# A change to a kernel

A Trainium2 kernel in raw Bass for eight cores. Each change is traced through the code before it is run; then its result is given, and at the end why.

## The inputs

From the reference program:

~~~python
kernel_name = 'mk_adaln_d1_jaxref_1024_ee6137'
def setup_inputs(seed: int = 0):
    np.random.seed(seed)
    _w = jnp.asarray
    def _L0_attn_setup():
        import math
        import jax, jax.numpy as jnp
        import numpy as np
        EMB = 1024
        HEADS = 16
        HEAD_DIM = EMB // HEADS
        def _srms_norm(x, eps=1e-12):
            dtype = x.dtype
            xf = x.astype(jnp.float32)
            scale = 1.0 / math.sqrt(x.shape[-1])
            n = jnp.linalg.norm(xf * scale, axis=-1, keepdims=True)
            return (xf / jnp.maximum(n, eps)).astype(dtype)
        key = jax.random.key(seed)
        ks = jax.random.split(key, 6)
        b, l = (4, 4096)
        x = jax.random.normal(ks[0], (b, l, EMB), dtype=jnp.float32)
        std = math.sqrt(2.0 / (EMB + EMB))
        Wq = jax.random.normal(ks[1], (EMB, EMB), dtype=jnp.float32) * std
        Wk = jax.random.normal(ks[2], (EMB, EMB), dtype=jnp.float32) * std
        Wv = jax.random.normal(ks[3], (EMB, EMB), dtype=jnp.float32) * std
        Wu = jax.random.normal(ks[4], (EMB, EMB), dtype=jnp.float32) * std
        Wo = jax.random.normal(ks[5], (EMB, EMB), dtype=jnp.float32) * std
        return {'x': x, 'Wq': Wq, 'Wk': Wk, 'Wv': Wv, 'Wu': Wu, 'Wo': Wo}
    _L0_attn_in = _L0_attn_setup()
    def _L0_ffn_setup():
        import jax, jax.numpy as jnp
        import numpy as np
        QMAX = 127.0
        EPS = 1e-08
        def _quantize_per_token(x):
            amax = jnp.clip(jnp.max(jnp.abs(x), axis=-1, keepdims=True), EPS, None)
            scale = amax / QMAX
            x_q = jnp.clip(jnp.round(x / scale), -128, 127)
            return (x_q, scale)
        def _quantize_per_channel(w):
            amax = jnp.clip(jnp.max(jnp.abs(w), axis=-1, keepdims=True), EPS, None)
            scale = amax / QMAX
            w_q = jnp.clip(jnp.round(w / scale), -128, 127)
            return (w_q, scale)
        key = jax.random.key(seed)
        k1, k2, k3 = jax.random.split(key, 3)
        B, S, DIN, DOUT = (8, 4096, 1024, 1024)
        x = jax.random.normal(k1, (B, S, DIN), dtype=jnp.float32)
        weight = jax.random.normal(k2, (DOUT, DIN), dtype=jnp.float32) * 0.02
        bias = jax.random.normal(k3, (DOUT,), dtype=jnp.float32)
        return {'x': x, 'weight': weight, 'bias': bias}
    _L0_ffn_in = _L0_ffn_setup()
    _L0_c = _w((lambda *s: np.random.randn(*s).astype(np.float32) * 0.05)(8, 1024))
    _L0_wmod = _w((lambda *s: np.random.randn(*s).astype(np.float32) * 0.05)(1024, 6 * 1024) * (1024 ** -0.5))
    _d = {
        "L0_attn_x": _L0_attn_in["x"],
        "L0_attn_Wq": _L0_attn_in["Wq"],
        "L0_attn_Wk": _L0_attn_in["Wk"],
        "L0_attn_Wv": _L0_attn_in["Wv"],
        "L0_attn_Wu": _L0_attn_in["Wu"],
        "L0_attn_Wo": _L0_attn_in["Wo"],
        "L0_ffn_weight": _L0_ffn_in["weight"],
        "L0_ffn_bias": _L0_ffn_in["bias"],
        "L0_c": _L0_c,
        "L0_wmod": _L0_wmod,
    }
    _x0 = _d["L0_attn_x"]
    _d["L0_attn_x"] = jax.random.normal(jax.random.fold_in(jax.random.key(seed), 1), (8, 2048, 1024), dtype=_x0.dtype)
    del _x0
    return _d
~~~

## The kernel

This version passes the check below.

~~~python
import math
import numpy as np
import concourse.bass as bass
import concourse.mybir as mybir
from concourse.bass_utils import run_bass_kernel_spmd
F32 = mybir.dt.float32
BF16 = mybir.dt.bfloat16
F16 = mybir.dt.float16
AF = mybir.ActivationFunctionType
ALU = mybir.AluOpType
AX = mybir.AxisListType.X
D = 1024
T = 2048
NT = 4
NG = 16
NC = 8
HALF = 1536.0
UP = 1024.0
XR = 5
SR = 3
class Queue:
    def __init__(self, nc, name):
        self.sem = nc.alloc_semaphore("s_" + name)
        self.items = []
        self.n = 0
    def do(self, fn, *after, inc=True):
        self.items.append(([t for t in after if t is not None], fn, self.sem if inc else None, 1))
        if inc:
            self.n += 1
        return (self.sem, self.n)
    def dma(self, slot, out, in_, *after, add=False):
        slot.n += 16
        how = {"accum_op": ALU.add} if add else {}
        self.items.append(([t for t in after if t is not None],
                           lambda e: e.dma_start(out=out, in_=in_, **how), slot.sem, 16))
        return (slot.sem, slot.n)
    def emit(self, eng):
        seen = {}
        for after, fn, sem, step in self.items:
            need = {}
            for s, v in after:
                if v > need.get(s.name, (s, 0))[1]:
                    need[s.name] = (s, v)
            for s, v in need.values():
                if v > seen.get(s.name, 0):
                    eng.wait_ge(s, v)
                    seen[s.name] = v
            if fn is None:
                continue
            ins = fn(eng)
            if sem is not None:
                ins.then_inc(sem, step)
class Slot:
    def __init__(self, nc, name):
        self.sem = nc.alloc_semaphore("d_" + name)
        self.n = 0
def build_nc():
    nc = bass.Bass("TRN2", target_bir_lowering=False,
                   detect_race_conditions=False)
    def dram(name, shape, dt=F32, kind="ExternalInput"):
        return nc.dram_tensor(name, shape, dt, kind=kind)
    d_x = dram("x_tm", [T, D])
    d_w = {w: dram(w, [128, 2, NC, 512]) for w in ("wv", "wq", "wu")}
    d_w["wk"] = dram("wk", [128, NC, D])
    d_wo = dram("wo", [128, NC, D])
    d_fw = dram("ffn_w", [128, NC, D])
    d_fb = dram("ffn_b", [128, NC])
    d_cr = dram("c_row", [1, D])
    d_wa = dram("wmod_a", [128, NC, 2 * D])
    d_wb = dram("wmod_b", [128, 4, NC, D])
    d_rows = dram("rows", [6, D], kind="Internal")
    d_idb = dram("ident_bf", [128, 128], BF16)
    d_idh = dram("ident_h", [128, 128], F16)
    d_blk = dram("blocks_bf", [128, 128], BF16)
    d_out = dram("out_tm", [T, D], kind="ExternalOutput")
    BASE, CAP = 17440, 229368
    size = {F32: 4, BF16: 2, F16: 2}
    cur = [BASE]
    def sb(name, shape, dt=F32, at=None):
        nbytes = int(np.prod(shape[1:])) * size[dt]
        off = cur[0] if at is None else at
        if at is None:
            cur[0] = off + ((nbytes + 31) // 32) * 32
        assert off + nbytes <= CAP, f"SBUF overflow: {name} {off + nbytes - CAP}"
        return nc.alloc_sbuf_tensor_at(name, list(shape), dt, offset=off)
    h1_at = cur[0]
    h1 = sb("h1", [128, NT, NC, 512], BF16)
    wk_at = cur[0]
    wk = sb("wk_s", [128, NC, D], BF16)
    wv_at = cur[0]
    wv = sb("wv_s", [128, 2, NC, 512], BF16)
    wq_at = cur[0]
    wq = sb("wq_s", [128, 2, NC, 512], BF16)
    wu = sb("wu_s", [128, 2, NC, 512], BF16)
    wo = sb("wo_s", [128, NC, D], BF16)
    stage_at = cur[0]
    stage = [sb(f"stage{j}", [128, 2048]) for j in range(SR)]
    silr = sb("silr", [128, D])
    row_g = sb("row_g", [128, D])
    row_cb = sb("row_cb", [128, D])
    row_sb = sb("row_sb", [128, D])
    row_gbb = sb("row_gbb", [128, D])
    xr = [sb(f"xr{j}", [128, D]) for j in range(XR)]
    tmp_at = cur[0]
    xh = [sb(f"xh{j}", [128, D], BF16) for j in range(4)]
    kT = [sb(f"kT{j}", [128, D], BF16) for j in range(4)]
    vT = [sb(f"vT{j}", [128, D], BF16) for j in range(4)]
    tmp_end = cur[0]
    wa = [sb(f"wa{j}", [128, 2048], at=wq_at + 8192 * j) for j in range(NC)]
    xe = {g: sb(f"xe{g}", [128, D], at=h1_at + 16384 + 4096 * (g - 5)) for g in (5, 6, 7)}
    kT1 = [sb(f"kT1{j}", [128, D], BF16, at=h1_at + 24576 + 2048 * j) for j in range(4)]
    c_row = sb("c_row", [1, D], at=tmp_at)
    id_b = sb("id_b", [128, 128], BF16)
    id_h = sb("id_h", [128, 128], F16)
    blk = sb("blk", [128, 128], BF16)
    bias_c = sb("bias_c", [128, NC])
    on_f = sb("on_f", [1, 128])
    mod_c = [sb(f"mod_c{v}", [128, NC]) for v in range(4)]
    id_f = sb("id_f", [128, 128])
    ws_t = sb("ws_t", [NC, 128])
    warm = sb("warm", [128, 1])
    sgn_c = sb("sgn_c", [128, NC])
    abs_c = sb("abs_c", [128, NC])
    gbb_c = sb("gbb_c", [128, NC])
    sa_c = sb("sa_c", [128, NC])
    ca_c = sb("ca_c", [128, NC])
    ca1 = sb("ca1", [128, NC])
    ws_c = sb("ws_c", [128, NC])
    wm_c = sb("wm_c", [128, NC])
    wr_c = sb("wr_c", [128, NC])
    cst = sb("cst", [128, 4])
    halfc, nhalf, mhalf, upc = (cst[:, j:j + 1] for j in range(4))
    bn6 = [sb(f"bn6_{j}", [128, 12]) for j in range(4)]
    mv = [sb(f"mv{j}", [128, 2]) for j in range(4)]
    rt = [sb(f"rt{j}", [128, 1]) for j in range(4)]
    nmr = [sb(f"nmr{j}", [128, 1]) for j in range(4)]
    b6 = [sb(f"b6_{j}", [128, 12]) for j in range(2)]
    m2 = [sb(f"m2_{j}", [128, 2]) for j in range(2)]
    s2 = [sb(f"s2_{j}", [128, 2]) for j in range(2)]
    sq = [sb(f"sq_{j}", [128, 1]) for j in range(2)]
    nm = [sb(f"nm_{j}", [128, 1]) for j in range(2)]
    ve = [sb(f"ve{j}", [128, 1]) for j in range(2)]
    r2 = [sb(f"r2_{j}", [128, 1]) for j in range(2)]
    am = [sb(f"am{j}", [128, 1]) for j in range(2)]
    xs = [sb(f"xs{j}", [128, 1]) for j in range(4)]
    rs = [sb(f"rs{j}", [128, 1]) for j in range(2)]
    kv_bd = sb("kv_bd", [128, NC, 128], BF16)
    fq = sb("fq", [128, NC, D], BF16, at=wk_at)
    q_s = sb("q_s", [128, NC, 512], BF16, at=wv_at)
    u_s = [sb("u_s0", [128, NC, 512], BF16, at=wv_at + 8192),
           sb("u_s1", [128, NC, 512], BF16, at=tmp_at + 8192)]
    wi = [sb(f"wi{j}", [128, D], F16, at=tmp_at + 2048 * j) for j in range(8)]
    xq = [sb(f"xq{j}", [128, D], F16, at=stage_at + 16384 + 2048 * j) for j in range(2)]
    xqT = [sb(f"xqT{j}", [128, NC, 128], BF16, at=stage_at + 20480 + 2048 * j) for j in range(2)]
    osq = [sb(f"osq{j}", [128, 512], BF16, at=tmp_at + 16384 + 1024 * j) for j in range(2)]
    rn = [sb(f"rn{j}", [128, 512], F32, at=tmp_at + 18432 + 2048 * j) for j in range(2)]
    scr = sb("scr", [128, D], BF16, at=tmp_at + 22528)
    assert tmp_at + 24576 <= tmp_end
    h2 = [sb(f"h2_{j}", [128, D], F32, at=stage_at + 4096 * j) for j in range(4)]
    pb = [nc.alloc_psum_tensor(f"pb{i}", [128, 512], F32) for i in range(8)]
    def bank16(i, dt=BF16):
        return pb[i][:].bitcast(dt)
    PE, DVE, ACT, POOL, SP = (Queue(nc, n) for n in ("pe", "dve", "act", "pool", "sp"))
    sl_x = {POOL: [Slot(nc, f"x{j}") for j in range(XR)],
            SP: [Slot(nc, f"xb{j}") for j in range(XR)]}
    sl_f = [Slot(nc, f"fill{j}") for j in range(NT)]
    sl_o = [Slot(nc, f"o{j}") for j in range(XR)]
    sl_y = [Slot(nc, f"y{j}") for j in range(4)]
    sl_z = [Slot(nc, f"z{j}") for j in range(2)]
    sl_s = [Slot(nc, f"st{j}") for j in range(SR)]
    sl_a = [Slot(nc, f"a{j}") for j in range(NC)]
    sl_w = {(w, hf): Slot(nc, f"{w}{hf}") for w in ("wv", "wq", "wu") for hf in range(2)}
    sl_e = {g: Slot(nc, f"xe{g}") for g in (5, 6, 7)}
    sl_k8 = [Slot(nc, f"wk{dc}") for dc in range(NC)]
    sl_c = Slot(nc, "const")
    sl_r = Slot(nc, "crow")
    sl_p = [Slot(nc, f"put{k}") for k in range(6)]
    sl_g = [Slot(nc, f"get{k}") for k in range(6)]
    x_tok = {}
    x_free = {}
    def xbuf(g):
        return xe[g] if g in xe else xr[g % XR]
    def x_prev(g):
        return g - 2 * XR if g - XR in xe else g - XR
    def load_x(q, key, g, after):
        s = key % XR
        if key in xe:
            x_tok[key] = q.dma(sl_e[key], xe[key][:], bass.AP(d_x, g * 128 * D, [[D, 128], [1, D]]), *after)
            return
        x_tok[key] = q.dma(sl_x[q][s], xr[s][:],
                           bass.AP(d_x, g * 128 * D, [[D, 128], [1, D]]), *after)
    w_tok = {}
    def load_wk(dc):
        w_tok["wk", dc] = POOL.dma(sl_k8[dc], wk[:, dc], bass.AP(d_w["wk"], dc * D, [[NC * D, 128], [1, D]]))
    def load_w(w, dst, hf, *after):
        w_tok[w, hf] = POOL.dma(sl_w[w, hf], dst[:, hf],
                                bass.AP(d_w[w], hf * NC * 512,
                                        [[2 * NC * 512, 128], [512, NC], [1, 512]]), *after)
    st_tok = {}
    st_free = {}
    wa_free = {}
    stream = ([(d_wb, (v * NC + 2 * c) * D, 4 * NC * D) for v in range(3) for c in range(4)]
              + [(d_wo, 2 * c * D, NC * D) for c in range(4)]
              + [(d_wb, (3 * NC + 2 * c) * D, 4 * NC * D) for c in range(4)]
              + [(d_fw, 2 * c * D, NC * D) for c in range(4)])
    AT = {"ga": 0, "sb": 4, "cb": 8, "wo": 12, "gb": 16, "ffn": 20}
    def load_stage(n, *after):
        if n < len(stream):
            src, off, row = stream[n]
            st_tok[n] = SP.dma(sl_s[n % SR], stage[n % SR][:], bass.AP(src, off, [[row, 128], [1, 2048]]),
                               st_free.get(n - SR), wa_free[NC - 1], *after)
    def staged(n, t):
        st_free[n] = t
        load_stage(n + SR)
    t_cr = SP.dma(sl_r, c_row[:], d_cr.ap())
    wa_tok = {}
    first = {0: (0, 1), 1: (2, 3), 2: (4, 5), 3: (6,), 4: (7,)}
    for dc in range(NC):
        for g in first.get(dc, ()):
            load_x(SP, g, g, ())
        wa_tok[dc] = SP.dma(sl_a[dc], wa[dc][:],
                            bass.AP(d_wa, dc * 2 * D, [[NC * 2 * D, 128], [1, 2048]]))
        if dc == 0:
            SP.dma(sl_c, id_b[:], d_idb.ap())
            SP.dma(sl_c, id_h[:], d_idh.ap())
            SP.dma(sl_c, blk[:], d_blk.ap())
            t_const = SP.dma(sl_c, bias_c[:], d_fb.ap())
    t_ones = DVE.do(lambda e: e.memset(on_f[:], 1.0))
    t_half = DVE.do(lambda e: e.memset(halfc, HALF))
    t_half = DVE.do(lambda e: e.memset(nhalf, -HALF))
    t_up = DVE.do(lambda e: e.memset(upc, math.log(UP)))
    t_mh = DVE.do(lambda e: e.memset(mhalf, -0.5))
    t_kvz = DVE.do(lambda e: e.memset(kv_bd[:], 0.0))
    for hf in range(2):
        t = PE.do(lambda e, hf=hf: e.matmul(pb[4 + hf][:], on_f[0:1, :], c_row[:, 512 * hf:512 * hf + 512],
                                            start=True, stop=True), t_cr, t_ones)
        t_silr = ACT.do(lambda e, hf=hf: e.activation(out=silr[:, 512 * hf:512 * hf + 512], in_=pb[4 + hf][:],
                                                      func=AF.Silu), t)
    xh_tok = {}
    tp_tok = {}
    ev_tok = {}
    mod_tok = {}
    nm_tok = {}
    def stats(g):
        j = g % 4
        x = xbuf(g)
        for hf in range(2):
            t = DVE.do(lambda e, hf=hf: e.bn_stats(
                out=bn6[j][:, 6 * hf:6 * hf + 6], in_=x[:, 512 * hf:512 * hf + 512]), x_tok[g])
        t = DVE.do(lambda e: e.bn_aggr(out=mv[j][:], in_=bn6[j][:]), t, nm_tok.get(g - 4))
        t = POOL.do(lambda e: e.tensor_scalar(out=rt[j][:], in0=mv[j][:, 1:2], scalar1=1e-5, scalar2=None,
                                              op0=ALU.add), t, xh_tok.get(g - 4))
        t = POOL.do(lambda e: e.tensor_tensor(out=rt[j][:], in0=rt[j][:], in1=mhalf, op=ALU.pow), t, t_mh)
        nm_tok[g] = POOL.do(lambda e: e.tensor_scalar(
            out=nmr[j][:], in0=mv[j][:, 0:1], scalar1=rt[j][:, 0:1], scalar2=-1.0,
            op0=ALU.mult, op1=ALU.mult), t)
    def xhat(g):
        i, j = divmod(g, 4)
        x = xbuf(g)
        xh_tok[g] = x_free[g] = ACT.do(lambda e: e.activation(
            out=xh[j][:], in_=x[:], func=AF.Identity, scale=rt[j][:, 0:1], bias=nmr[j][:, 0:1]),
            nm_tok[g], tp_tok.get((i - 1, 3)), t_silr if g < 2 else None)
    def transp(i, c):
        bank = bank16(2 + c % 2)
        for d in range(2):
            dc = 2 * c + d
            for j in range(4):
                tp = PE.do(lambda e, d=d, dc=dc, j=j: e.transpose(
                    out=bank[:, 512 * d + 128 * j:512 * d + 128 * j + 128],
                    in_=xh[j][:, 128 * dc:128 * dc + 128], identity=id_b[:]),
                    xh_tok[4 * i + j], t_const,
                    ev_tok.get((i, 2 * c - 3)) if c >= 2 else ev_tok.get((i - 1, 2 * c + 5)),
                    inc=(d == 1 and j == 3))
        tp_tok[i, c] = tp
        if i == 0:
            t = ACT.do(lambda e: e.copy(
                out=h1[:, i, 2 * c:2 * c + 2],
                in_=bank.rearrange("p (c o) -> p c o", c=2)), tp)
            ev_tok[i, 2 * c] = ev_tok[i, 2 * c + 1] = t
            return
        for d in range(2):
            dc = 2 * c + d
            if i == 1 and c % 2:
                ev_tok[i, dc] = DVE.do(lambda e, d=d, dc=dc: e.tensor_scalar(
                    out=h1[:, i, dc], in0=bank[:, 512 * d:512 * d + 512], scalar1=ca1[:, dc:dc + 1],
                    scalar2=sa_c[:, dc:dc + 1], op0=ALU.mult, op1=ALU.add), tp, mod_tok[dc])
                continue
            ev_tok[i, dc] = ACT.do(lambda e, d=d, dc=dc: e.activation(
                out=h1[:, i, dc], in_=bank[:, 512 * d:512 * d + 512], func=AF.Identity,
                scale=ca1[:, dc:dc + 1], bias=sa_c[:, dc:dc + 1]), tp, mod_tok[dc],
                kv_tok.get((1, 3)) if i == 3 else None)
    ring = {"banks": [4, 5, 6], "n": 0, "free": {}}
    def take():
        b = ring["banks"][ring["n"] % len(ring["banks"])]
        ring["n"] += 1
        return b, ring["free"].get(b)
    def mm8(lhs, rhs, bank, *after, each=None):
        for dc in range(NC):
            t = PE.do(lambda e, dc=dc: e.matmul(pb[bank][:], lhs(dc), rhs(dc),
                                                start=(dc == 0), stop=(dc == NC - 1)),
                      *after, each(dc) if each else None, inc=(dc == NC - 1))
        return t
    b7 = [None]
    k_tok, v_tok, kv_tok = {}, {}, {}
    kp_tok, vp_tok = {}, {}
    def kbuf(i, j):
        return kT1[j] if i == 1 else kT[j]
    def kproj(i, hf, j):
        b, free = take()
        t = kp_tok[i] = mm8(lambda dc: h1[:, i, dc, 128 * j:128 * j + 128], lambda dc: wk[:, dc, 512 * hf:512 * hf + 512],
                            b, free, w_tok["wk", NC - 1], each=lambda dc: ev_tok[i, dc])
        k_tok[i, j] = ring["free"][b] = ACT.do(lambda e: e.activation(
            out=kbuf(i, j)[:, 512 * hf:512 * hf + 512], in_=pb[b][:], func=AF.Relu, scale=0.125),
            t, kv_tok.get((0 if i == 2 else i - 1, j)) if i != 1 else None)
    k_free, k_last = {}, {}
    k_six = list(zip((4, 5, 6, 0, 1, 7), [(hf, j) for hf in range(2) for j in range(4)]))
    def k_step(dc):
        for b, (hf, j) in k_six:
            k_last[b] = PE.do(lambda e, b=b, hf=hf, j=j: e.matmul(
                pb[b][:], h1[:, 0, dc, 128 * j:128 * j + 128], wk[:, dc, 512 * hf:512 * hf + 512],
                start=(dc == 0), stop=(dc == NC - 1)),
                ev_tok[0, dc], w_tok["wk", dc], t_silr, inc=(dc == NC - 1))
        if dc < NC - 1:
            return
        for b, (hf, j) in k_six:
            k_tok[0, j] = k_free[b] = ACT.do(lambda e, b=b, hf=hf, j=j: e.activation(
                out=kT[j][:, 512 * hf:512 * hf + 512], in_=pb[b][:], func=AF.Relu, scale=0.125), k_last[b])
        for b in ring["banks"]:
            ring["free"][b] = k_free[b]
        b7[0] = k_free[7]
    def vproj(i, hf, j):
        b, free = take()
        t = vp_tok[i] = mm8(lambda dc: h1[:, i, dc, 128 * j:128 * j + 128], lambda dc: wv[:, hf, dc],
                            b, free, w_tok["wv", hf])
        v_tok[i, j] = ring["free"][b] = ACT.do(lambda e: e.copy(
            out=vT[j][:, 512 * hf:512 * hf + 512], in_=pb[b][:]), t, kv_tok.get((i - 1, j)))
    def kvprod(i, j):
        for p in range(NC):
            t = PE.do(lambda e, p=p: e.matmul(
                pb[p // 4][:, 128 * (p % 4):128 * (p % 4) + 128],
                kbuf(i, j)[:, 128 * p:128 * p + 128], vT[j][:, 128 * p:128 * p + 128],
                start=(i == 0 and j == 0 and p % 4 == 0),
                stop=(i == NT - 1 and j == 3 and p % 4 == 3)),
                k_tok[i, j], v_tok[i, j], k_free[0], k_free[1], inc=(p == NC - 1))
        kv_tok[i, j] = t
    row_tok, col_tok = {}, {}
    fold_tok = [None]
    put_tok = {}
    def mod_piece(v, c):
        n = AT[("ga", "sb", "cb", "gb")[v]] + c
        s = stage[n % SR]
        for d in range(2):
            col_tok[v] = DVE.do(lambda e, d=d: e.scalar_tensor_tensor(
                out=s[:, D * d:D * d + D], in0=s[:, D * d:D * d + D], scalar=1.0, in1=silr[:],
                op0=ALU.mult, op1=ALU.mult, accum_out=mod_c[v][:, 2 * c + d:2 * c + d + 1]),
                st_tok[n], t_silr)
        staged(n, col_tok[v])
    def put(k, col, *after):
        put_tok[k] = POOL.dma(sl_p[k], bass.AP(d_rows, k * D, [[NC, 128], [1, NC]]), col[:], *after)
    def get(k, row, *after):
        row_tok[k] = POOL.dma(sl_g[k], row[:], bass.AP(d_rows, k * D, [[0, 128], [1, D]]),
                              put_tok[k], *after)
    def mod_fin(v):
        m = mod_c[v]
        t = col_tok[v]
        if v == 2:
            t = DVE.do(lambda e: e.tensor_scalar_add(out=m[:], in0=m[:], scalar1=1.0), t)
        elif v != 1:
            t1 = DVE.do(lambda e: e.tensor_scalar(out=sgn_c[:], in0=m[:], scalar1=0.0, scalar2=2.0,
                                                  op0=ALU.is_ge, op1=ALU.mult), t)
            t = DVE.do(lambda e: e.scalar_tensor_tensor(out=abs_c[:], in0=sgn_c[:], scalar=1.0, in1=m[:],
                                                        op0=ALU.subtract, op1=ALU.mult), t1)
            t = DVE.do(lambda e: e.tensor_scalar_max(out=abs_c[:], in0=abs_c[:], scalar1=0.25), t)
            t = DVE.do(lambda e: e.scalar_tensor_tensor(out=m[:], in0=sgn_c[:], scalar=1.0, in1=abs_c[:],
                                                        op0=ALU.subtract, op1=ALU.mult), t)
        if v == 3:
            t = DVE.do(lambda e: e.tensor_tensor(out=gbb_c[:], in0=m[:], in1=bias_c[:], op=ALU.mult),
                       t, t_const)
        col_tok[v] = t
    def row(v, dst, *after):
        put(v, mod_c[v], col_tok[v])
        get(v, dst, *after)
    def wo_piece(c):
        n = AT["wo"] + c
        s = stage[n % SR]
        for d in range(2):
            t = DVE.do(lambda e, d=d: e.tensor_tensor(
                out=wo[:, 2 * c + d], in0=s[:, 1024 * d:1024 * d + 1024], in1=row_g[:], op=ALU.mult),
                st_tok[n], row_tok[0])
        fold_tok[0] = t
        staged(n, t)
    fw_tok, wi_free, fq_tok = {}, {}, {}
    def ffn_quant(ec):
        c, d = divmod(ec, 2)
        n = AT["ffn"] + c
        w = stage[n % SR][:, 1024 * d:1024 * d + 1024]
        t = DVE.do(lambda e: e.tensor_reduce(
            out=wm_c[:, ec:ec + 1], in_=w, axis=AX, op=ALU.max, apply_absolute_value=True), st_tok[n])
        t = DVE.do(lambda e: e.tensor_scalar(
            out=ws_c[:, ec:ec + 1], in0=wm_c[:, ec:ec + 1], scalar1=1e-8, scalar2=1.0 / 127.0,
            op0=ALU.max, op1=ALU.mult), t)
        t = DVE.do(lambda e: e.reciprocal(out=wr_c[:, ec:ec + 1], in_=ws_c[:, ec:ec + 1]), t)
        fw_tok[ec] = DVE.do(lambda e: e.tensor_scalar(
            out=wi[ec][:], in0=w, scalar1=wr_c[:, ec:ec + 1], scalar2=HALF,
            op0=ALU.mult, op1=ALU.add), t, tp_tok[NT - 1, 3],
            kv_tok[NT - 1, 3] if ec > 3 else None)
        if d:
            staged(n, fw_tok[ec])
    def ffn_transp(ec):
        bank = bank16(7, F16)
        for ic in range(NC):
            tp = PE.do(lambda e, ic=ic: e.transpose(
                out=bank[:, 128 * ic:128 * ic + 128], in_=wi[ec][:, 128 * ic:128 * ic + 128],
                identity=id_h[:]), fw_tok[ec], b7[0], t_const, inc=(ic == NC - 1))
        wi_free[ec] = tp
        b7[0] = fq_tok[ec] = ACT.do(lambda e: e.activation(
            out=fq[:, :, 128 * ec:128 * ec + 128],
            in_=bank.rearrange("p (c o) -> p c o", c=NC), func=AF.Identity, bias=nhalf),
            tp, t_half, kp_tok[NT - 1])
    def wa_sum(dc):
        for col, k in ((ca_c, 0), (sa_c, 1)):
            t = DVE.do(lambda e, col=col, k=k: e.scalar_tensor_tensor(
                out=wa[dc][:, D * k:D * k + D], in0=wa[dc][:, D * k:D * k + D], scalar=1.0, in1=silr[:],
                op0=ALU.mult, op1=ALU.mult, accum_out=col[:, dc:dc + 1]), wa_tok[dc], t_silr)
        wa_free[dc] = t
        mod_tok[dc] = DVE.do(lambda e: e.tensor_scalar_add(
            out=ca1[:, dc:dc + 1], in0=ca_c[:, dc:dc + 1], scalar1=1.0), t)
    def scale(dc):
        ev_tok[0, dc] = DVE.do(lambda e: e.tensor_scalar(
            out=h1[:, 0, dc], in0=h1[:, 0, dc], scalar1=ca1[:, dc:dc + 1], scalar2=sa_c[:, dc:dc + 1],
            op0=ALU.mult, op1=ALU.add), ev_tok[0, dc], mod_tok[dc])
    eight = [(hf, j) for hf in range(2) for j in range(4)]
    scaled = 0
    for dc in range(NC):
        for g in first.get(dc, ()):
            stats(g)
            xhat(g)
            load_wk(g)
        if dc == 1:
            for c in range(4):
                transp(0, c)
        wa_sum(dc)
        while 0 < dc >= scaled:
            scale(scaled)
            k_step(scaled)
            scaled += 1
        if dc > 3:
            transp(1, dc - 4)
    t_idf = DVE.do(lambda e: e.tensor_copy(out=id_f[:], in_=id_b[:]), t_const)
    def more_x(g):
        load_x(POOL, g, g, (x_free[x_prev(g)],))
    load_w("wv", wv, 0, wa_tok[6])
    for g in (8, 9):
        more_x(g)
    load_w("wv", wv, 1)
    for g in (10, 11, 12):
        more_x(g)
    for n in range(SR):
        load_stage(n, w_tok["wv", 0])
    def piece(v, c):
        mod_piece(v, c)
        if c == 3:
            mod_fin(v)
    mods = [lambda v=v, c=c: piece(v, c) for v in range(4) for c in range(4)]
    mods[12:12] = [lambda c=c: wo_piece(c) for c in range(4)]
    def mod():
        if mods:
            mods.pop(0)()
    for hf, j in eight[6:]:
        kproj(0, hf, j)
    for n, (hf, j) in enumerate(eight):
        kproj(1, hf, j)
        if n > 3:
            stats(4 + n)
    for n, (hf, j) in enumerate(eight):
        vproj(0, hf, j)
        if 1 < n < 6:
            xhat(6 + n)
            if n < 5:
                more_x(11 + n)
        mod()
        if n >= 5:
            kvprod(0, n - 5)
    for n, (hf, j) in enumerate(eight):
        vproj(1, hf, j)
        if n == 0:
            kvprod(0, 3)
        if n >= 5:
            kvprod(1, n - 5)
        if n < 4:
            transp(2, n)
            stats(12 + n)
        if n == 3:
            row(0, row_g)
        mod()
    load_w("wq", wq, 0, wa_free[NC - 1])
    row(1, row_sb)
    load_w("wq", wq, 1)
    row(2, row_cb)
    for h in range(2):
        load_w("wu", wu, h)
    for n, (hf, j) in enumerate(eight):
        kproj(2, hf, j)
        if n == 0:
            kvprod(1, 3)
        if n < 4:
            mod()
        else:
            xhat(8 + n)
    row(3, row_g, fold_tok[0])
    put(4, gbb_c, col_tok[3])
    get(4, row_gbb)
    for n, (hf, j) in enumerate(eight):
        vproj(2, hf, j)
        if n >= 5:
            kvprod(2, n - 5)
        if 1 < n < 6:
            transp(3, n - 2)
    for n, (hf, j) in enumerate(eight):
        kproj(3, hf, j)
        if n == 0:
            kvprod(2, 3)
    for n, (hf, j) in enumerate(eight):
        vproj(3, hf, j)
        if n >= 5:
            kvprod(3, n - 5)
    def load_ln():
        ACT.do(lambda e: e.activation(out=warm[:], in_=halfc, func=AF.Ln), t_half)
    load_ln()
    u_tok, q_tok, ou_tok, o_tok = {}, {}, {}, {}
    w_done, f_done = {}, {}
    o_free, s_free = {}, {}
    osq_tok, ln_tok, rn_tok, ot_tok, s_tok = {}, {}, {}, {}, {}
    t_kv = [None]
    x_t, u_bank = {}, {}
    def qproj(i, ec):
        b, free = take()
        t = mm8(lambda dc: wq[:, ec // 4, dc, 128 * (ec % 4):128 * (ec % 4) + 128],
                lambda dc: h1[:, i, dc], b, free, w_tok["wq", ec // 4])
        if i == 0 and ec > 1:
            q_tok[i, ec] = ring["free"][b] = DVE.do(lambda e: e.tensor_scalar(
                out=q_s[:, ec], in0=pb[b][:], scalar1=0.0, scalar2=0.125, op0=ALU.max, op1=ALU.mult),
                t, vp_tok[NT - 1])
            return
        q_tok[i, ec] = ring["free"][b] = ACT.do(lambda e: e.activation(
            out=q_s[:, ec], in_=pb[b][:], func=AF.Relu, scale=0.125), t, vp_tok[NT - 1],
            ou_tok.get((i - 1, ec)))
    def uproj(i, ec):
        b, free = take()
        t = mm8(lambda dc: wu[:, ec // 4, dc, 128 * (ec % 4):128 * (ec % 4) + 128],
                lambda dc: h1[:, i, dc], b, free, w_tok["wu", ec // 4])
        u_bank[i, ec] = b, t
    def usilu(i, ec):
        b, t = u_bank[i, ec]
        u_tok[i, ec] = ring["free"][b] = ACT.do(lambda e: e.activation(
            out=u_s[i % 2][:, ec], in_=pb[b][:], func=AF.Silu), t, vp_tok[NT - 1], kv_tok[NT - 1, 3],
            w_done.get(4 * (i - 2) + 3), wi_free[NC - 1] if i else None)
        ou_tok[i, ec] = DVE.do(lambda e: e.tensor_tensor(
            out=u_s[i % 2][:, ec], in0=q_s[:, ec], in1=u_s[i % 2][:, ec], op=ALU.mult),
            ot_tok[8 * i + ec], u_tok[i, ec])
    def ohead(i, p):
        b = p % 2
        n = 8 * i + p
        o_tok[i, p] = PE.do(lambda e: e.matmul(pb[b][:], kv_bd[:, p], q_s[:, p], start=True, stop=True),
                            q_tok[i, p], t_kv[0], o_free.get(b))
        osq_tok[n] = ACT.do(lambda e: e.activation(out=osq[n % 2][:], in_=pb[b][:], func=AF.Square,
                                                   scale=UP),
                            o_tok[i, p], s_tok.get(n - 2), kv_tok[NT - 1, 3])
    def shead(i, p):
        b = p % 2
        n = 8 * i + p
        s_tok[n] = PE.do(lambda e: e.matmul(pb[2][:], blk[:], osq[n % 2][:], start=True, stop=True),
                         osq_tok[n], ln_tok.get(n - 1), t_const, ev_tok[NT - 1, 7])
        ln_tok[n] = t = ACT.do(lambda e: e.activation(
            out=rn[n % 2][:], in_=pb[2][:], func=AF.Ln, scale=1.0 / 64.0),
            s_tok[n], ot_tok.get(n - 2))
        rn_tok[n] = ACT.do(lambda e: e.activation(
            out=rn[n % 2][:], in_=rn[n % 2][:], func=AF.Exp, scale=-0.5, bias=upc), t, t_up)
        ot_tok[n] = o_free[b] = DVE.do(lambda e: e.scalar_tensor_tensor(
            out=q_s[:, p], in0=rn[n % 2][:], scalar=1e12, in1=pb[b][:],
            op0=ALU.min, op1=ALU.mult), rn_tok[n], o_tok[i, p])
    def last_head(i):
        shead(i, 7)
        usilu(i, 0)
    def xunit(i, n):
        if n < 8:
            qproj(i, n)
            if n > 1:
                shead(i, n - 2)
            if n:
                ohead(i, n - 1)
        else:
            uproj(i, n - 8)
            if n == 8:
                shead(i, 6)
                ohead(i, 7)
                if i == 0:
                    last_head(0)
            else:
                usilu(i, n - 8)
    xq_tok, xqT_tok, y_tok, t_tok = {}, {}, {}, {}
    h_tok, hb_tok, r_tok, am_tok, x_p, sq_tok = {}, {}, {}, {}, {}, {}
    acts = {}
    def wproj(g, hf, act=False):
        i, j = divmod(g, 4)
        x = xr[(NG + g) % XR]
        a = g % 2
        acts[g] = act
        b, free = take()
        t = mm8(lambda dc: u_s[i % 2][:, dc, 128 * j:128 * j + 128],
                lambda dc: wo[:, dc, 512 * hf:512 * hf + 512], b, free, ou_tok[i, 7], fold_tok[0])
        w_done[g] = t
        sl = slice(512 * hf, 512 * hf + 512)
        if act:
            x_t[g, hf] = ring["free"][b] = DVE.do(lambda e: e.scalar_tensor_tensor(
                out=x[:, sl], in0=pb[b][:], scalar=1.0, in1=x[:, sl], op0=ALU.mult, op1=ALU.add,
                accum_out=s2[a][:, hf:hf + 1]), t, x_tok[NG + g])
        else:
            x_t[g, hf] = ring["free"][b] = DVE.do(lambda e: e.tensor_tensor(
                out=x[:, sl], in0=pb[b][:], in1=x[:, sl], op=ALU.add), t, x_tok[NG + g])
    def norm1(g):
        x = xr[(NG + g) % XR]
        a = g % 2
        if acts[g]:
            t = DVE.do(lambda e: e.tensor_scalar(
                out=nm[a][:], in0=s2[a][:, 0:1], scalar1=s2[a][:, 1:2], scalar2=-1.0 / D,
                op0=ALU.add, op1=ALU.mult), x_t[g, 0], x_t[g, 1])
            sq_tok[g] = ACT.do(lambda e: e.activation(
                out=scr[:], in_=x[:], func=AF.Square, bias=nm[a][:, 0:1], accum_out=sq[a][:]),
                t, kv_tok[NT - 1, 3])
            tv, var, k = sq_tok[g], sq[a], 1.0 / D
            mean, op = nm[a], ALU.add
        else:
            for hf in range(2):
                t = DVE.do(lambda e, hf=hf: e.bn_stats(out=b6[a][:, 6 * hf:6 * hf + 6],
                                                      in_=x[:, 512 * hf:512 * hf + 512]), x_t[g, hf])
            t = DVE.do(lambda e: e.bn_aggr(out=m2[a][:], in_=b6[a][:]), t)
            tv, var, k = t, m2[a][:, 1:2], 1.0
            mean, op = m2[a], ALU.subtract
        tv = POOL.do(lambda e: e.tensor_scalar(out=ve[a][:], in0=var[:, 0:1], scalar1=k, scalar2=1e-5,
                                               op0=ALU.mult, op1=ALU.add), tv)
        r_tok[g] = POOL.do(lambda e: e.tensor_tensor(out=r2[a][:], in0=ve[a][:], in1=mhalf,
                                                     op=ALU.pow), tv, t_mh, hb_tok.get(g - 2))
        h_tok[g] = DVE.do(lambda e: e.scalar_tensor_tensor(
            out=h2[g % 4][:], in0=x[:], scalar=mean[:, 0:1], in1=row_cb[:], op0=op, op1=ALU.mult),
            row_tok[2], y_out.get(g - 4), t, fw_tok[7])
    def norm2(g):
        a = g % 2
        h = h2[g % 4]
        t = hb_tok[g] = DVE.do(lambda e: e.scalar_tensor_tensor(
            out=h[:], in0=h[:], scalar=r2[a][:, 0:1], in1=row_sb[:],
            op0=ALU.mult, op1=ALU.add), h_tok[g], r_tok[g], row_tok[1])
        t = DVE.do(lambda e: e.tensor_reduce(out=am[a][:], in_=h[:], axis=AX, op=ALU.max,
                                             apply_absolute_value=True), t)
        t = DVE.do(lambda e: e.tensor_scalar(out=xs[g % 4][:], in0=am[a][:], scalar1=1e-8,
                                             scalar2=1.0 / 127.0, op0=ALU.max, op1=ALU.mult),
                   t, y_tok.get(g - 4))
        am_tok[g] = DVE.do(lambda e: e.reciprocal(out=rs[a][:], in_=xs[g % 4][:]),
                           t, xq_tok.get(g - 2))
    def quant(g):
        a = g % 2
        xq_tok[g] = ACT.do(lambda e: e.activation(
            out=xq[a][:], in_=h2[g % 4][:], func=AF.Identity, scale=rs[a][:, 0:1], bias=halfc),
            am_tok[g], t_half, t_tok.get(g - 2), fw_tok[NC - 1])
    def tquant(g):
        a = g % 2
        bank = bank16(7, F16)
        for ic in range(NC):
            tp = PE.do(lambda e, ic=ic: e.transpose(
                out=bank[:, 128 * ic:128 * ic + 128], in_=xq[a][:, 128 * ic:128 * ic + 128],
                identity=id_h[:]), xq_tok[g], b7[0], inc=(ic == NC - 1))
        t_tok[g] = tp
        b7[0] = xqT_tok[g] = ACT.do(lambda e: e.activation(
            out=xqT[a][:], in_=bank.rearrange("p (c o) -> p c o", c=NC), func=AF.Identity,
            bias=nhalf), tp, f_done.get(g - 2), fw_tok[NC - 1])
    def fproj(g, hf):
        key = NG + g
        x = xr[key % XR]
        a = g % 2
        b, free = take()
        sl = slice(512 * hf, 512 * hf + 512)
        t = mm8(lambda ic: xqT[a][:, ic], lambda ic: fq[:, ic, sl], b, free, xqT_tok[g], fq_tok[7])
        f_done[g] = t
        y_tok[g] = ring["free"][b] = DVE.do(lambda e: e.scalar_tensor_tensor(
            out=h2[g % 4][:, sl], in0=pb[b][:], scalar=xs[g % 4][:, 0:1], in1=row_g[:, sl],
            op0=ALU.mult, op1=ALU.mult), t, row_tok["gws"])
        if g == NG - 1:
            t = DVE.do(lambda e: e.tensor_tensor(out=x[:, sl], in0=x[:, sl], in1=h2[g % 4][:, sl],
                                                 op=ALU.add), y_tok[g], xg_tok[0])
            y_out[g, hf] = SP.dma(sl_z[hf], out_half(g, hf), x[:, sl], t, fill_tok[g // 4])
        elif hf:
            y_out[g] = POOL.dma(sl_y[g % 4], out_rows(g), h2[g % 4][:], y_tok[g], x_out[g], add=True)
    y_out, x_out, fill_tok = {}, {}, {}
    xg_tok = [None]
    def out_rows(g):
        return bass.AP(d_out, g * 128 * D, [[D, 128], [1, D]])
    def out_half(g, hf):
        return bass.AP(d_out, g * 128 * D + 512 * hf, [[D, 128], [1, 512]])
    def fill():
        for i in range(NT):
            fill_tok[i] = SP.dma(sl_f[i], bass.AP(d_out, i * 512 * D, [[D, 128], [128 * D, 4], [1, D]]),
                                 bass.AP(row_gbb, 0, [[D, 128], [0, 4], [1, D]]), row_tok[4])
    def residual(g):
        key = NG + g
        if g == NG - 1:
            xg_tok[0] = DVE.do(lambda e: e.tensor_tensor(
                out=xr[key % XR][:], in0=xr[key % XR][:], in1=row_gbb[:], op=ALU.add),
                h_tok[g], sq_tok[g], row_tok[4])
            return
        x_out[g] = POOL.dma(sl_o[key % XR], out_rows(g), xr[key % XR][:], x_t[g, 0], x_t[g, 1],
                            fill_tok[g // 4], add=True)
        if g + XR < NG:
            load_x(SP, key + XR, g + XR, (x_out[g], h_tok[g], sq_tok.get(g)))
    kvprod(NT - 1, 3)
    for b in range(2):
        for s in range(2):
            src = bass.AP(pb[b], 64 * s * 512 + 64 * s, [[512, 64], [128, 4], [1, 64]])
            t_kv[0] = ACT.do(lambda e, b=b, s=s, src=src: e.copy(
                out=kv_bd[64 * s:64 * s + 64, 4 * b:4 * b + 4, 64 * s:64 * s + 64], in_=src),
                kv_tok[NT - 1, 3], t_kvz)
    o_free[0] = o_free[1] = t_kv[0]
    ring["banks"] = [4, 5, 6, 3]
    ring["n"] = 0
    ring["free"][3] = ev_tok[NT - 1, 7]
    for g in range(XR):
        load_x(SP, NG + g, g, (x_free.get(NG + g - XR),))
    def last_row():
        t = PE.do(lambda e: e.matmul(pb[7][0:NC, 0:128], ws_c[:], id_f[:], start=True, stop=True),
                  fw_tok[NC - 1], t_idf, b7[0])
        b7[0] = t = DVE.do(lambda e: e.tensor_copy(out=ws_t[:], in_=pb[7][0:NC, 0:128]), t)
        put_tok[5] = POOL.dma(sl_p[5], bass.AP(d_rows, 5 * D, [[128, NC], [1, 128]]), ws_t[:], t)
        get(5, silr, col_tok[3])
    def gws():
        row_tok["gws"] = DVE.do(lambda e: e.tensor_tensor(out=row_g[:], in0=row_g[:], in1=silr[:],
                                                          op=ALU.mult), row_tok[3], row_tok[5])
    for n in range(16):
        xunit(0, n)
        if 5 < n < 14:
            ffn_quant(n - 6)
        if n > 8:
            ffn_transp(n - 9)
    load_ln()
    fill()
    for g in range(NG):
        i, j = divmod(g, 4)
        act = j >= 2 or i == NT - 1
        if i + 1 < NT:
            xunit(i + 1, 4 * j)
            if g:
                quant(g - 1)
            else:
                ffn_transp(NC - 1)
            wproj(g, 0, act)
            if j == 2:
                last_head(i + 1)
            xunit(i + 1, 4 * j + 1)
            wproj(g, 1, act)
            norm1(g)
            if g == 0:
                last_row()
            xunit(i + 1, 4 * j + 2)
            if g:
                tquant(g - 1)
            if g > 1:
                fproj(g - 2, 0)
            norm2(g)
            xunit(i + 1, 4 * j + 3)
            if j == 3 and i + 2 < NT:
                load_ln()
            if g > 1:
                fproj(g - 2, 1)
            residual(g)
            if g == 1:
                gws()
            continue
        if j == 0:
            quant(g - 1)
        wproj(g, 0, act)
        wproj(g, 1, act)
        norm1(g)
        fproj(g - 2, 0)
        norm2(g)
        tquant(g - 1)
        fproj(g - 2, 1)
        quant(g)
        residual(g)
    fproj(NG - 2, 0)
    tquant(NG - 1)
    fproj(NG - 2, 1)
    for hf in range(2):
        fproj(NG - 1, hf)
    SP.do(None, *y_out.values(), inc=False)
    with nc.Block() as block:
        @block.sync
        def _(eng):
            SP.emit(eng)
        @block.gpsimd
        def _(eng):
            POOL.emit(eng)
        @block.vector
        def _(eng):
            DVE.emit(eng)
        @block.scalar
        def _(eng):
            ACT.emit(eng)
        @block.tensor
        def _(eng):
            PE.emit(eng)
    return nc
def _layout(w):
    return np.ascontiguousarray(w.T.reshape(8, 128, 2, 512).transpose(1, 2, 0, 3))
def kernel(L0_attn_x, L0_attn_Wq, L0_attn_Wk, L0_attn_Wv, L0_attn_Wu,
           L0_attn_Wo, L0_ffn_weight, L0_ffn_bias, L0_c, L0_wmod):
    import ml_dtypes
    bf = ml_dtypes.bfloat16
    x = np.ascontiguousarray(np.asarray(L0_attn_x, dtype=np.float32))
    wmod = np.asarray(L0_wmod, np.float32).reshape(8, 128, 6, 1024)
    shared = {
        "wq": _layout(np.asarray(L0_attn_Wq, np.float32)),
        "wk": np.ascontiguousarray(
            np.asarray(L0_attn_Wk, np.float32).T.reshape(8, 128, 1024).transpose(1, 0, 2)),
        "wv": _layout(np.asarray(L0_attn_Wv, np.float32)),
        "wu": _layout(np.asarray(L0_attn_Wu, np.float32)),
        "wo": np.ascontiguousarray(
            np.asarray(L0_attn_Wo, np.float32).T.reshape(8, 128, 1024).transpose(1, 0, 2)),
        "ffn_w": np.ascontiguousarray(
            np.asarray(L0_ffn_weight, np.float32).reshape(8, 128, 1024).transpose(1, 0, 2)),
        "ffn_b": np.ascontiguousarray(np.asarray(L0_ffn_bias, np.float32).reshape(128, 8)),
        "wmod_a": np.ascontiguousarray(
            wmod.reshape(1024, 6, 8, 128)[:, [1, 0]].transpose(3, 2, 1, 0)).reshape(128, 8, 2048),
        "wmod_b": np.ascontiguousarray(
            wmod.reshape(1024, 6, 128, 8)[:, 2:].transpose(2, 1, 3, 0)),
        "ident_bf": np.eye(128).astype(bf),
        "ident_h": np.eye(128).astype(np.float16),
        "blocks_bf": np.kron(np.eye(2), np.ones((64, 64))).astype(bf),
    }
    carr = np.asarray(L0_c, np.float32)
    in_maps = []
    for b in range(8):
        m = dict(shared)
        m["x_tm"] = np.ascontiguousarray(x[b])
        m["c_row"] = np.ascontiguousarray(carr[b:b + 1])
        in_maps.append(m)
    nc = build_nc()
    res = run_bass_kernel_spmd(nc, in_maps, core_ids=list(range(8)))
    return np.stack([np.asarray(res.results[b]["out_tm"]) for b in range(8)])
~~~

## The check

Each version is built for the chip and then run in the instruction-level simulator with its race detector on. The run must end, and the outputs must be finite and agree with the reference within bounds. A version can fail by a data race, a semaphore race, a deadlock, NaN or inf, wrong values, a read of memory that it has not written, or a refusal by the build. The simulator fills memory that was never written with NaN and refuses most reads of bytes that still belong to an earlier tile. The race detector takes semaphore waits and drains, with what follows from them, as order. Queue order serves between TensorE's matmuls and transposes, except in the row-tile case below; on another engine it does not order a compute instruction's write after an earlier compute instruction's read, whatever the distance. It also counts as data races, when nothing orders them, two engines on one PSUM bank and 32-partition quadrant, reads included; two matmuls from different row tiles of one tiling mode into one bank and quadrant; and two Pool instructions in which different Q7 cores both read or both write the same 16 partitions, the cores being counted from each operand's start partition. A wait on an engine's compute instruction covers its earlier compute instructions. Most reads of SBUF or PSUM bytes last written under another tensor's name are refused, padding included.

## Change 1, to the kernel above

~~~diff
--- before.py
+++ after.py
@@ -166,9 +166,9 @@
     sl_f = [Slot(nc, f"fill{j}") for j in range(NT)]
     sl_o = [Slot(nc, f"o{j}") for j in range(XR)]
     sl_y = [Slot(nc, f"y{j}") for j in range(4)]
-    sl_z = [Slot(nc, f"z{j}") for j in range(2)]
+    sl_z = [Slot(nc, f"z{j}") for j in range(3)]
     sl_s = [Slot(nc, f"st{j}") for j in range(SR)]
-    sl_a = [Slot(nc, f"a{j}") for j in range(NC)]
+    sl_a = [Slot(nc, f"a{j}") for j in range(2 * NC)]
     sl_w = {(w, hf): Slot(nc, f"{w}{hf}") for w in ("wv", "wq", "wu") for hf in range(2)}
     sl_e = {g: Slot(nc, f"xe{g}") for g in (5, 6, 7)}
     sl_k8 = [Slot(nc, f"wk{dc}") for dc in range(NC)]
@@ -218,8 +218,9 @@
     for dc in range(NC):
         for g in first.get(dc, ()):
             load_x(SP, g, g, ())
-        wa_tok[dc] = SP.dma(sl_a[dc], wa[dc][:],
-                            bass.AP(d_wa, dc * 2 * D, [[NC * 2 * D, 128], [1, 2048]]))
+        for k in range(2):
+            wa_tok[dc, k] = SP.dma(sl_a[2 * dc + k], wa[dc][:, D * k:D * k + D],
+                                   bass.AP(d_wa, (2 * dc + k) * D, [[NC * 2 * D, 128], [1, D]]))
         if dc == 0:
             SP.dma(sl_c, id_b[:], d_idb.ap())
             SP.dma(sl_c, id_h[:], d_idh.ap())
@@ -280,7 +281,7 @@
             return
         for d in range(2):
             dc = 2 * c + d
-            if i == 1 and c % 2:
+            if i == 1 and c == 3:
                 ev_tok[i, dc] = DVE.do(lambda e, d=d, dc=dc: e.tensor_scalar(
                     out=h1[:, i, dc], in0=bank[:, 512 * d:512 * d + 512], scalar1=ca1[:, dc:dc + 1],
                     scalar2=sa_c[:, dc:dc + 1], op0=ALU.mult, op1=ALU.add), tp, mod_tok[dc])
@@ -421,7 +422,7 @@
         for col, k in ((ca_c, 0), (sa_c, 1)):
             t = DVE.do(lambda e, col=col, k=k: e.scalar_tensor_tensor(
                 out=wa[dc][:, D * k:D * k + D], in0=wa[dc][:, D * k:D * k + D], scalar=1.0, in1=silr[:],
-                op0=ALU.mult, op1=ALU.mult, accum_out=col[:, dc:dc + 1]), wa_tok[dc], t_silr)
+                op0=ALU.mult, op1=ALU.mult, accum_out=col[:, dc:dc + 1]), wa_tok[dc, k], t_silr)
         wa_free[dc] = t
         mod_tok[dc] = DVE.do(lambda e: e.tensor_scalar_add(
             out=ca1[:, dc:dc + 1], in0=ca_c[:, dc:dc + 1], scalar1=1.0), t)
@@ -449,7 +450,7 @@
     t_idf = DVE.do(lambda e: e.tensor_copy(out=id_f[:], in_=id_b[:]), t_const)
     def more_x(g):
         load_x(POOL, g, g, (x_free[x_prev(g)],))
-    load_w("wv", wv, 0, wa_tok[6])
+    load_w("wv", wv, 0, wa_tok[6, 1])
     for g in (8, 9):
         more_x(g)
     load_w("wv", wv, 1)
@@ -659,43 +660,58 @@
                            t, xq_tok.get(g - 2))
     def quant(g):
         a = g % 2
-        xq_tok[g] = ACT.do(lambda e: e.activation(
-            out=xq[a][:], in_=h2[g % 4][:], func=AF.Identity, scale=rs[a][:, 0:1], bias=halfc),
-            am_tok[g], t_half, t_tok.get(g - 2), fw_tok[NC - 1])
+        n = 2 if g == NG - 1 else 1
+        for k in range(n):
+            sl = slice(D // n * k, D // n * (k + 1))
+            xq_tok[g] = xq_tok[g, k] = ACT.do(lambda e, sl=sl: e.activation(
+                out=xq[a][:, sl], in_=h2[g % 4][:, sl], func=AF.Identity, scale=rs[a][:, 0:1], bias=halfc),
+                am_tok[g], t_half, t_tok.get(g - 2), fw_tok[NC - 1])
     def tquant(g):
         a = g % 2
         bank = bank16(7, F16)
+        n = 2 if g == NG - 1 else 1
+        m = NC // n
+        t_part = {}
         for ic in range(NC):
-            tp = PE.do(lambda e, ic=ic: e.transpose(
+            t_part[ic // m] = PE.do(lambda e, ic=ic: e.transpose(
                 out=bank[:, 128 * ic:128 * ic + 128], in_=xq[a][:, 128 * ic:128 * ic + 128],
-                identity=id_h[:]), xq_tok[g], b7[0], inc=(ic == NC - 1))
-        t_tok[g] = tp
-        b7[0] = xqT_tok[g] = ACT.do(lambda e: e.activation(
-            out=xqT[a][:], in_=bank.rearrange("p (c o) -> p c o", c=NC), func=AF.Identity,
-            bias=nhalf), tp, f_done.get(g - 2), fw_tok[NC - 1])
+                identity=id_h[:]), xq_tok[g, ic // m], b7[0], inc=(ic % m == m - 1))
+        t_tok[g] = t_part[n - 1]
+        for k in range(n):
+            t = ACT.do(lambda e, k=k: e.activation(
+                out=xqT[a][:, m * k:m * k + m],
+                in_=bank[:, D // n * k:D // n * (k + 1)].rearrange("p (c o) -> p c o", c=m),
+                func=AF.Identity, bias=nhalf), t_part[k], f_done.get(g - 2), fw_tok[NC - 1])
+            for ic in range(m * k, m * k + m):
+                xqT_tok[g, ic] = t
+        b7[0] = t
     def fproj(g, hf):
         key = NG + g
         x = xr[key % XR]
         a = g % 2
-        b, free = take()
-        sl = slice(512 * hf, 512 * hf + 512)
-        t = mm8(lambda ic: xqT[a][:, ic], lambda ic: fq[:, ic, sl], b, free, xqT_tok[g], fq_tok[7])
-        f_done[g] = t
-        y_tok[g] = ring["free"][b] = DVE.do(lambda e: e.scalar_tensor_tensor(
-            out=h2[g % 4][:, sl], in0=pb[b][:], scalar=xs[g % 4][:, 0:1], in1=row_g[:, sl],
-            op0=ALU.mult, op1=ALU.mult), t, row_tok["gws"])
-        if g == NG - 1:
-            t = DVE.do(lambda e: e.tensor_tensor(out=x[:, sl], in0=x[:, sl], in1=h2[g % 4][:, sl],
-                                                 op=ALU.add), y_tok[g], xg_tok[0])
-            y_out[g, hf] = SP.dma(sl_z[hf], out_half(g, hf), x[:, sl], t, fill_tok[g // 4])
-        elif hf:
-            y_out[g] = POOL.dma(sl_y[g % 4], out_rows(g), h2[g % 4][:], y_tok[g], x_out[g], add=True)
+        for c0, c1 in ((512, 768), (768, 1024)) if (g, hf) == (NG - 1, 1) else ((512 * hf, 512 * hf + 512),):
+            b, free = take()
+            sl = slice(c0, c1)
+            ps = pb[b][:, 0:c1 - c0]
+            for ic in range(NC):
+                t = PE.do(lambda e, ic=ic, sl=sl, ps=ps: e.matmul(
+                    ps, xqT[a][:, ic], fq[:, ic, sl], start=(ic == 0), stop=(ic == NC - 1)),
+                    free, xqT_tok[g, ic], fq_tok[7], inc=(ic == NC - 1))
+            f_done[g] = t
+            y_tok[g] = ring["free"][b] = DVE.do(lambda e, sl=sl, ps=ps: e.scalar_tensor_tensor(
+                out=h2[g % 4][:, sl], in0=ps, scalar=xs[g % 4][:, 0:1], in1=row_g[:, sl],
+                op0=ALU.mult, op1=ALU.mult), t, row_tok["gws"])
+            if g == NG - 1:
+                t = DVE.do(lambda e, sl=sl: e.tensor_tensor(out=x[:, sl], in0=x[:, sl], in1=h2[g % 4][:, sl],
+                                                            op=ALU.add), y_tok[g], xg_tok[0])
+                y_out[g, c0] = SP.dma(sl_z[c0 // 256 - hf], bass.AP(d_out, g * 128 * D + c0, [[D, 128], [1, c1 - c0]]),
+                                      x[:, sl], t, fill_tok[g // 4])
+            elif hf:
+                y_out[g] = POOL.dma(sl_y[g % 4], out_rows(g), h2[g % 4][:], y_tok[g], x_out[g], add=True)
     y_out, x_out, fill_tok = {}, {}, {}
     xg_tok = [None]
     def out_rows(g):
         return bass.AP(d_out, g * 128 * D, [[D, 128], [1, D]])
-    def out_half(g, hf):
-        return bass.AP(d_out, g * 128 * D + 512 * hf, [[D, 128], [1, 512]])
     def fill():
         for i in range(NT):
             fill_tok[i] = SP.dma(sl_f[i], bass.AP(d_out, i * 512 * D, [[D, 128], [128 * D, 4], [1, D]]),
@@ -784,9 +800,9 @@
         fproj(g - 2, 1)
         quant(g)
         residual(g)
-    fproj(NG - 2, 0)
+    for hf in range(2):
+        fproj(NG - 2, hf)
     tquant(NG - 1)
-    fproj(NG - 2, 1)
     for hf in range(2):
         fproj(NG - 1, hf)
     SP.do(None, *y_out.values(), inc=False)
~~~

### Trace

1. Hunks in diff order.
 - `sl_z` grows from 2 to 3 slots and `sl_a` from 8 to 16, which is nine more semaphores.
 - Each `wa[dc]` load becomes two DMAs of 1024 columns, with keys `wa_tok[dc, k]`.
 - In `transp`, the DVE evacuation for `i == 1` now runs only at `c == 3`, so `c == 1` moves to ACT (bank 3, `h1[:,1,2:4]`).
 - `wa_sum` waits on `wa_tok[dc, k]`.
 - `load_w("wv", ...)` waits on `wa_tok[6, 1]`.
 - `quant` for g = 15 becomes two ACT halves of `xq[1]`.
 - `tquant` for g = 15 becomes two groups of four transposes and two ACT evacuations, all in bank 7.
 - `fproj(15, 1)` becomes two groups of 256 columns, each with its own bank, and waits on `xqT_tok[g, ic]`. `out_half` goes.
 - The tail runs `fproj(14, 0)`, `fproj(14, 1)`, then `tquant(15)`.

2. Semaphores. The sum is 5 queues, 10 `sl_x`, 4 `sl_f`, 5 `sl_o`, 4 `sl_y`, 3 `sl_z`, 3 `sl_s`, 16 `sl_a`, 6 `sl_w`, 3 `sl_e`, 8 `sl_k8`, 2 singles, 6 puts and 6 gets, which is 81. The Trainium skill's overview gives 256 per NeuronCore. There is room.

3. The `wa` loads. For dc = 0 the offsets are 0 and 1024 elements in a row of 16384; for dc = 7 they are 14336 and 15360, ending at 16384. Destinations `wa[dc][:, D*k:D*k+D]` are the exact slices that `wa_sum` reads for that k. Each half has its own slot, `sl_a[2 * dc + k]`, used once to 16, so no wait can be met by another DMA. Is `wa_free[7]` still proof that all 16 loads landed? It is the DVE instruction for k = 1 of dc = 7, and earlier DVE instructions waited on every other half; a wait on an engine's compute instruction covers its earlier compute instructions. The stage loads and `load_w("wq", ...)` that reuse those bytes take `wa_free[NC - 1]`, so the overlap is ordered.

4. `wv` load. `wa` starts at `wq_at`, which lies after `wv`, so `wa_tok[6, 1]` only paces this DMA. Nothing in this load depends on it for bytes.

5. `transp(1, 1)` on ACT. It runs at dc = 5. Its waits are `tp`, `mod_tok[2]` and `mod_tok[3]`; both were put on DVE by `wa_sum(2)` and `wa_sum(3)`, ahead of this. The extra `kv_tok` wait applies only to `i == 3`. Could ACT block itself? The PE transposes need `xh_tok[4..7]`, and `xhat(7)` was queued on ACT at dc = 4, earlier. Bank 3 for c = 3 is refilled after `ev_tok[1, 3]`, now the second ACT evacuation, which covers the d = 0 one. `tp` fires after all eight transposes, so no PE write shares the bank with these reads. `kproj(1, ...)` reads `ev_tok[1, dc]` for each dc, so its order holds.

6. `quant(15)`. `n = 2`, slices 0:512 and 512:1024. `xq_tok[15, 0]` and `xq_tok[15, 1]` are successive ACT counts; `xq_tok[15]` is the second. For other g, `n = 1` and only `xq_tok[g, 0]` exists; `tquant` there has m = 8, so `ic // 8` is 0 for every ic. The keys match.

7. `tquant(15)` on PE. `m = 4`. ic 0..3 write f16 columns 0:512 of bank 7, after `xq_tok[15, 0]` and the old `b7[0]` (the evacuation of g = 14); ic 3 increments. ic 4..7 write columns 512:1024, after `xq_tok[15, 1]` and the same old `b7[0]`; ic 7 increments. `b7[0]` is reassigned only after the k loop, so the second group carries no wait on the first evacuation.

8. `tquant(15)` on ACT. Evacuation k = 0 reads `bank[:, 0:512]`, waiting on `t_part[0]` (ic 3), `f_done.get(13)` and `fw_tok[7]`. Evacuation k = 1 waits on `t_part[1]`. Does anything keep k = 0 apart from ic 4..7? Two directions are possible.
 - ACT after PE: k = 0 needs the PE count of ic 3, one lower than that of ic 7. No other wait of k = 0 refers to a later PE instruction; `f_done[13]` is much earlier.
 - PE after ACT: ic 4..7 need the ACT count of the second `quant(15)` half. On ACT that half is queued before evacuation k = 0, so its count does not cover the evacuation.
 Neither direction is closed.

9. Are the two accesses in one bank and quadrant? `bank16(7, F16)` is `pb[7]` bitcast, one 2 KiB bank. 1024 f16 columns fill it; columns 0:512 and 512:1024 are its two 1 KiB halves. Both accesses span 128 partitions, hence all four quadrants. The Trainium skill's PSUM page says that a TensorE write against a ScalarE read in one bank and quadrant collides even at disjoint columns, and that guarding goes by bank and quadrant, not by address. The check counts the same pair as a data race.

10. Does timing make them meet? In the tail `quant(15)` is queued before `residual(15)` and before 16 matmuls of `fproj(14, ·)`, so by the time PE reaches `tquant(15)` both halves of `xq[1]` are likely done. PE then issues eight transposes back to back, and ACT wakes at ic 3. If instead `quant` half 1 is late, ic 0..3 finish while ACT is still in that half; then ACT starts evacuation k = 0 just as PE is released for ic 4..7. Overlap is natural both ways, and the missing order does not depend on the schedule.

11. For g < 15, `n = 1`: one evacuation waits on ic 7, and the next `tquant` waits on `b7[0]`. Only g = 15 is exposed.

12. `fproj(15, 1)`. Groups (512, 768) and (768, 1024) each call `take()`, giving separate banks with `free` tokens of their last DVE reader. `ps` is 256 columns at the start of a bank. Slots: c0 = 0 gives `sl_z[0]`; 512 gives 2 − 1 = 1; 768 gives 3 − 1 = 2. All three tokens are in `y_out`, so the final SP wait covers them. The output pieces cover 0:512, 512:768 and 768:1024 once. Default arguments bind `sl` and `ps`; b is used at build time only.

13. Tail order. `fproj(14, 1)` before `tquant(15)` needs `xqT_tok[14, ic]`, set by `tquant(14)` in the last loop trip. `xqT[1]` is rewritten after `f_done[13]`, which is the hf = 1 group. No cycle arises.

14. Weighing. Space, keys, slots, values and waits elsewhere hold. The single fault is in `tquant(15)`: ACT evacuation k = 0 of `pb[7]` and PE transposes ic 4..7 into `pb[7]` are unordered on every schedule. The forecast is a data race in the form of a PSUM bank conflict.

Verdict before the run: it fails with a data race (chance of passing: 4 in 100).

### Result

The version failed with a data race.

~~~text
PsumBankConflict: PSUM bank conflict (core 0): PE WRITE(pb7) and the earlier Activation READ(pb7) both use PSUM bank 7, partitions 0-31, and nothing orders them: the earlier instruction is Activation instruction #321 and engine PE is only synchronized with Activation instructions through #320.
Prior Instruction I-2131 : ACT Activation out=[dt.bfloat16@xqT1_166_set:[[1024, 128], [1, 512]]] in=[dt.float16@pb7_set:[[1024, 128], [1, 512]], dt.float32@cst_111_set+1:[[4, 128], [1, 1]], 1, 0] func=ActivationFunctionType.Identity  update:S[s_act]++1
Current Instruction I-4420 :  PE Matmult out=[dt.float16@pb7_set+512:[[1024, 128], [1, 128]]] in=[dt.float16@id_h_91_set:[[128, 128], [1, 128]], dt.float16@xq1_164_set+512:[[1024, 128], [1, 128]]] start_tensor_calc=True stop_tensor_calc=True is_transpose=True tile_size=(128, 128) tile_position=(0, 0) 
~~~

## Trying a fix

Step 8 found this fault, with step 9 on the bank. Activation #321 is evacuation k = 0 of `tquant(15)`, reading `pb7` columns 0:512. The PE transpose ic = 4, writing at `pb7_set+512`, is synchronized only through #320, the second half of `quant(15)`. The second transpose group needs its own bank.

~~~diff
--- before.py
+++ after.py
@@ -669,5 +669,5 @@
     def tquant(g):
         a = g % 2
-        bank = bank16(7, F16)
+        banks = (bank16(7, F16), bank16(2, F16))
         n = 2 if g == NG - 1 else 1
         m = NC // n
@@ -675,11 +675,13 @@
         for ic in range(NC):
             t_part[ic // m] = PE.do(lambda e, ic=ic: e.transpose(
-                out=bank[:, 128 * ic:128 * ic + 128], in_=xq[a][:, 128 * ic:128 * ic + 128],
-                identity=id_h[:]), xq_tok[g, ic // m], b7[0], inc=(ic % m == m - 1))
+                out=banks[ic // m][:, 128 * (ic % m):128 * (ic % m) + 128],
+                in_=xq[a][:, 128 * ic:128 * ic + 128],
+                identity=id_h[:]), xq_tok[g, ic // m], b7[0],
+                ln_tok[8 * NT - 1] if ic >= m else None, inc=(ic % m == m - 1))
         t_tok[g] = t_part[n - 1]
         for k in range(n):
             t = ACT.do(lambda e, k=k: e.activation(
                 out=xqT[a][:, m * k:m * k + m],
-                in_=bank[:, D // n * k:D // n * (k + 1)].rearrange("p (c o) -> p c o", c=m),
+                in_=banks[k][:, 0:D // n].rearrange("p (c o) -> p c o", c=m),
                 func=AF.Identity, bias=nhalf), t_part[k], f_done.get(g - 2), fw_tok[NC - 1])
             for ic in range(m * k, m * k + m):
~~~

Transposes ic 4..7 now write columns 0:512 of bank 2 while evacuation k = 0 reads bank 7. Bank 2 is last read by `ln_tok[31]`, which the transposes wait for, and no later head uses it; the ring banks are 3 to 6. For g below 15 only bank 7 is used, as before. No semaphore or SBUF byte is added. The remaining risk is a second fault hidden by the first in the tail, though the walk of its waits finds none. Chance of passing: 93 in 100.

The patched version passed the check.

The pass confirms that separate banks close the conflict; the patched version was not run on a chip. It is a cure and keeps both halves of the split, with no other hunk given up. The wait on `ln_tok[8 * NT - 1]` adds no order, since `xq_tok[15, 1]` comes later on ACT. "The second transpose group needs its own bank" is too strong: a wait of ic 4..7 on the first evacuation would also serve, at the cost of the overlap.

## Why change 1 failed

The rule that decides the case, in the check and on the Trainium skill's PSUM page, is that two engines must not use one bank and quadrant unordered, disjoint columns included. In the starting kernel the one evacuation waited on ic 7, and the next `tquant` waited on `b7[0]`. The page records error 1004 and mostly wrong reads when such accesses overlap on trn2, so a run on a chip in which they overlap could end that way; not run here.

The trace in hindsight. Steps 8 and 9 decided it, and both hold. Recounted: 81 semaphores, nine of them new; the `sl_z` indices 0, 1 and 2; the exposed trip, g = 15. The timing in step 10 is an estimate, not run, and the verdict does not need it. The patched version leaves the `wa` split, the ACT evacuation in `transp(1, 1)`, the `fproj` pieces and the tail order untouched; the check passed with them together, and none was tested alone.

To carry over. When a change splits the evacuation of one PSUM bank into parts, check that every other engine's access to the same bank and quadrant, the later TensorE writes included, is ordered against each part's read, since disjoint columns of one bank and quadrant still conflict.
